# Synchronising the Pool engine's sample-mask setup with its later work in a two-layer mixing and feed-forward kernel

A Trainium2 kernel in raw Bass, reviewed for correctness before it was run.

## The reference

~~~python
import numpy as np
import jax
import jax.numpy as jnp
def _softmax(x, axis=-1):
    return jax.nn.softmax(x, axis=axis)
def _gelu(x):
    return jax.nn.gelu(x, approximate=True)
def _silu(x):
    return jax.nn.silu(x)
def _sigmoid(x):
    return jax.nn.sigmoid(x)
def _layernorm(x, axis=-1, eps=1e-05):
    m = jnp.mean(x, axis=axis, keepdims=True)
    v = jnp.var(x, axis=axis, keepdims=True)
    return (x - m) / jnp.sqrt(v + eps)
def _scatter_add(tgt, idx, src, axis=0):
    return tgt.at[idx].add(src)
def _segment_sum(src, seg, n):
    return jax.ops.segment_sum(src, seg, n)
kernel_name = 'mk_adaln_ffn_d2_seqx_r8_b0f2a8'
def setup_inputs(seed: int=0):
    np.random.seed(seed)
    _w = jnp.asarray
    def _rec_inputs():
        import jax
        import jax.numpy as jnp
        _rk = jax.random.key(seed)
        x = -7.109e-05 + 0.9999 * jax.random.normal(jax.random.fold_in(_rk, 1), (128, 32, 512), jnp.float32)
        _lenS = 32 - jax.random.randint(jax.random.fold_in(_rk, 7), (128,), 0, max(1, 32 // 4) + 1, jnp.int32)
        _lenS2 = 32 - jax.random.randint(jax.random.fold_in(_rk, 8), (128,), 0, max(1, 32 // 4) + 1, jnp.int32)
        itok_B_0_15 = jax.random.randint(jax.random.fold_in(_rk, 11), (128,), 0, 16, jnp.int32)
        itok_B_0_30 = jax.random.randint(jax.random.fold_in(_rk, 12), (128,), 0, 31, jnp.int32)
        return (x, itok_B_0_15, itok_B_0_30)
    x, itok_B_0_15, itok_B_0_30 = _rec_inputs()
    def _L0_cond_setup():
        import jax, jax.numpy as jnp
        import numpy as np
        B, C, T = (64, 32, 512)
        S, D = (16, 32)
        key = jax.random.key(seed)
        k1, k2, k3 = jax.random.split(key, 3)
        x = jax.random.normal(k1, (B, C, T), dtype=jnp.float32)
        condition = jax.random.randint(k2, (B,), 0, S, dtype=jnp.int64)
        bound = float(np.sqrt(6.0 / C))
        weights = jax.random.uniform(k3, (S, C, D), dtype=jnp.float32, minval=-bound, maxval=bound)
        return {'x': x, 'condition': condition, 'weights': weights}
    _L0_cond_all = _L0_cond_setup()
    _L0_cond_in = {k: v for k, v in _L0_cond_all.items() if k in ('weights',)}
    del _L0_cond_all
    def _L0_ffn_setup():
        import math
        import jax, jax.numpy as jnp
        import numpy as np
        SCALING = 16.0 / 32.0
        def real_fourier_orthogonal_multiply(c):
            n = c.shape[-1]
            sqrt_n = math.sqrt(n)
            pair_scale = math.sqrt(n / 2.0)
            max_f = (n - 1) // 2
            work = c.astype(jnp.float32)
            dc = (work[..., 0] * sqrt_n)[..., None].astype(jnp.complex64)
            cos = work[..., 1:1 + 2 * max_f:2] * pair_scale
            sin = work[..., 2:2 + 2 * max_f:2] * pair_scale
            mid = (cos - 1j * sin).astype(jnp.complex64)
            parts = [dc, mid]
            if n % 2 == 0:
                parts.append((work[..., -1] * sqrt_n)[..., None].astype(jnp.complex64))
            spectrum = jnp.concatenate(parts, axis=-1)
            return jnp.fft.irfft(spectrum, n=n, axis=-1).astype(c.dtype)
        key = jax.random.key(seed)
        ks = jax.random.split(key, 9)
        B, S, D_in, D_out, R0, R1, E = (4, 256, 512, 512, 32, 8, 3)
        x = jax.random.normal(ks[0], (B, S, D_in), dtype=jnp.float32)
        W_base = jax.random.normal(ks[1], (D_out, D_in), dtype=jnp.float32) * 0.02
        b_base = jax.random.normal(ks[2], (D_out,), dtype=jnp.float32) * 0.02
        enc0 = jax.random.normal(ks[3], (R0, D_in), dtype=jnp.float32) * 0.02
        enc1 = jax.random.normal(ks[4], (R1, D_in), dtype=jnp.float32) * 0.02
        coefs0 = jax.random.normal(ks[5], (E, D_out, R0), dtype=jnp.float32) * 0.02
        coefs1 = jax.random.normal(ks[6], (E, D_out, R1), dtype=jnp.float32) * 0.02
        mask0 = jax.random.randint(ks[7], (E, D_out, R0), 0, 2).astype(bool)
        mask1 = jax.random.randint(ks[8], (E, D_out, R1), 0, 2).astype(bool)
        return dict(x=x, W_base=W_base, b_base=b_base, enc0=enc0, enc1=enc1, coefs0=coefs0, coefs1=coefs1, mask0=mask0, mask1=mask1)
    _L0_ffn_all = _L0_ffn_setup()
    _L0_ffn_in = {k: v for k, v in _L0_ffn_all.items() if k in ('W_base', 'b_base', 'enc0', 'enc1', 'coefs0', 'coefs1', 'mask0', 'mask1')}
    del _L0_ffn_all
    def _L1_cond_setup():
        import jax, jax.numpy as jnp
        import numpy as np
        B, C, D, T, S = (64, 32, 32, 512, 32)
        key = jax.random.key(seed)
        k1, k2, k3 = jax.random.split(key, 3)
        x = jax.random.normal(k1, (B, C, T), dtype=jnp.float32)
        subjects = jax.random.randint(k2, (B,), 0, S, dtype=jnp.int64)
        weights = jax.random.normal(k3, (S, C, D), dtype=jnp.float32) * (1.0 / np.sqrt(C))
        return {'x': x, 'subjects': subjects, 'weights': weights}
    _L1_cond_all = _L1_cond_setup()
    _L1_cond_in = {k: v for k, v in _L1_cond_all.items() if k in ('weights',)}
    del _L1_cond_all
    def _L1_ffn_setup():
        import jax, jax.numpy as jnp
        import numpy as np
        import math
        IN_DIM = 512
        FEATURES = 512
        BATCH, SEQ = (8, 256)
        key = jax.random.key(seed)
        kx, kk = jax.random.split(key)
        x = jax.random.normal(kx, (BATCH, SEQ, IN_DIM), dtype=jnp.float32)
        kernel = jax.random.randint(kk, (IN_DIM, FEATURES), 0, 2) > 0
        scale = jnp.asarray(1.0 / math.sqrt(IN_DIM), dtype=jnp.float32)
        return {'x': x, 'kernel': kernel, 'scale': scale}
    _L1_ffn_all = _L1_ffn_setup()
    _L1_ffn_in = {k: v for k, v in _L1_ffn_all.items() if k in ('kernel', 'scale')}
    del _L1_ffn_all
    return {'x': x, 'itok_B_0_15': itok_B_0_15, 'itok_B_0_30': itok_B_0_30, 'L0_cond_weights': _L0_cond_in['weights'], 'L0_ffn_W_base': _L0_ffn_in['W_base'], 'L0_ffn_b_base': _L0_ffn_in['b_base'], 'L0_ffn_enc0': _L0_ffn_in['enc0'], 'L0_ffn_enc1': _L0_ffn_in['enc1'], 'L0_ffn_coefs0': _L0_ffn_in['coefs0'], 'L0_ffn_coefs1': _L0_ffn_in['coefs1'], 'L0_ffn_mask0': _L0_ffn_in['mask0'], 'L0_ffn_mask1': _L0_ffn_in['mask1'], 'L1_cond_weights': _L1_cond_in['weights'], 'L1_ffn_kernel': _L1_ffn_in['kernel'], 'L1_ffn_scale': _L1_ffn_in['scale']}
def reference(x, itok_B_0_15, itok_B_0_30, L0_cond_weights, L0_ffn_W_base, L0_ffn_b_base, L0_ffn_enc0, L0_ffn_enc1, L0_ffn_coefs0, L0_ffn_coefs1, L0_ffn_mask0, L0_ffn_mask1, L1_cond_weights, L1_ffn_kernel, L1_ffn_scale):
    import jax
    import jax.numpy as jnp
    def _L0_cond_ref(x, condition, weights):
        import jax, jax.numpy as jnp
        import numpy as np
        B, C, T = (64, 32, 512)
        S, D = (16, 32)
        W = weights[condition]
        return jnp.einsum('bct,bcd->bdt', x, W)
    def _L0_ffn_ref(x, W_base, b_base, enc0, enc1, coefs0, coefs1, mask0, mask1):
        import math
        import jax, jax.numpy as jnp
        import numpy as np
        SCALING = 16.0 / 32.0
        def real_fourier_orthogonal_multiply(c):
            n = c.shape[-1]
            sqrt_n = math.sqrt(n)
            pair_scale = math.sqrt(n / 2.0)
            max_f = (n - 1) // 2
            work = c.astype(jnp.float32)
            dc = (work[..., 0] * sqrt_n)[..., None].astype(jnp.complex64)
            cos = work[..., 1:1 + 2 * max_f:2] * pair_scale
            sin = work[..., 2:2 + 2 * max_f:2] * pair_scale
            mid = (cos - 1j * sin).astype(jnp.complex64)
            parts = [dc, mid]
            if n % 2 == 0:
                parts.append((work[..., -1] * sqrt_n)[..., None].astype(jnp.complex64))
            spectrum = jnp.concatenate(parts, axis=-1)
            return jnp.fft.irfft(spectrum, n=n, axis=-1).astype(c.dtype)
        base = jnp.einsum('bsd,od->bso', x, W_base) + b_base
        e0 = jnp.einsum('bsd,rd->bsr', x, enc0)
        e1 = jnp.einsum('bsd,rd->bsr', x, enc1)
        w0 = coefs0 * mask0.astype(coefs0.dtype)
        w1 = coefs1 * mask1.astype(coefs1.dtype)
        decoded = jnp.einsum('bsr,eor->ebso', e0, w0) + jnp.einsum('bsr,eor->ebso', e1, w1)
        transformed = real_fourier_orthogonal_multiply(decoded)
        update = transformed.sum(axis=0)
        return base + update * SCALING
    def _L1_cond_ref(x, subjects, weights):
        import jax, jax.numpy as jnp
        import numpy as np
        B, C, D, T, S = (64, 32, 32, 512, 32)
        w = weights[subjects]
        return jnp.einsum('bct,bcd->bdt', x, w)
    def _L1_ffn_ref(x, kernel, scale):
        import jax, jax.numpy as jnp
        import numpy as np
        import math
        IN_DIM = 512
        FEATURES = 512
        BATCH, SEQ = (8, 256)
        w = kernel.astype(x.dtype) * 2.0 - 1.0
        return scale * jnp.einsum('bsi,if->bsf', x, w)
    x = x + _L0_ffn_ref(_L0_cond_ref(x, itok_B_0_15, L0_cond_weights), L0_ffn_W_base, L0_ffn_b_base, L0_ffn_enc0, L0_ffn_enc1, L0_ffn_coefs0, L0_ffn_coefs1, L0_ffn_mask0, L0_ffn_mask1)
    x = x + _L1_ffn_ref(_L1_cond_ref(x, itok_B_0_30, L1_cond_weights), L1_ffn_kernel, L1_ffn_scale)
    return x
_drawn_inputs = setup_inputs
def setup_inputs(seed=0):
    import zlib
    import numpy as np
    out = dict(_drawn_inputs(seed))
    spreads = {}
    factors = {'L0_ffn_b_base': 3.453, 'L0_ffn_enc1': 3.061, 'L0_ffn_coefs1': 3.163}
    for name, (base, spread) in spreads.items():
        noise = np.random.default_rng([zlib.crc32(name.encode()), seed]).standard_normal(out[name].shape)
        drawn = base * np.exp(spread * noise) if base else spread * noise
        out[name] = jnp.asarray(drawn.astype(out[name].dtype))
    for name, factor in factors.items():
        out[name] = (out[name] * factor).astype(out[name].dtype)
    return out
~~~

## The kernel before

This version failed with a data race:

~~~text
RaceCondition: Serialization hazard (Pool instruction with Q7 core 0 writing SBUF partitions 32-47 then Pool instruction with Q7 core 2 writing SBUF partitions 32-47): the earlier instruction is Pool instruction #12 and engine Pool is only synchronized with Pool instructions through #10 when the current instruction issues; two Q7 cores both reading, or both writing, the same 16 SBUF partitions at the same time can corrupt data and hang the Pool engine (seen on trn2 hardware). Make the Pool engine wait for the earlier instruction's completion before it issues the current one.
Earlier instruction:
I-173 :  PL Memset out=[dt.float32@sample_mask_set+129:[[4, 32], [1, 1]]] mode=Const constant=1065353216  update:S[mask_ready]++1
Current instruction:
I-192 :  PL TensorTensor wait:S[x_loaded0]>=16 out=[dt.float32@x1_set:[[2048, 128], [1, 512]]] in=[dt.float32@x_in_set:[[2048, 128], [1, 512]], dt.float32@bias_set:[[512, 128], [1, 512]]] op=AluOpType.add  update:S[biased]++1
~~~

~~~python
from contextlib import ExitStack
import numpy as np
import concourse.bass as bass
from concourse import mybir
from concourse.bass import IndirectOffsetOnAxis
P = 128
SAMPLES, C, T = 128, 32, 512
PER_TILE = P // C
TILES = SAMPLES // PER_TILE
CHUNKS = T // P
KINDS0, KINDS1 = 16, 32
EXPERTS, R0, R1 = 3, 32, 8
R = R0 + R1
HALF = T // 2
QUARTER = T // 4 + 1
ENC_LOW = P // 2
SCALING = 16.0 / 32.0
LAYERS = 2
RING = 4
PAIR = 2
TURNS = TILES // RING
def fourier_basis():
    t = np.arange(QUARTER, dtype=np.float64)
    f = np.empty((T, QUARTER), np.float64)
    f[0] = 1.0 / np.sqrt(T)
    for k in range(1, (T - 1) // 2 + 1):
        angle = 2.0 * np.pi * ((k * t) % T) / T
        f[2 * k - 1] = np.sqrt(2.0 / T) * np.cos(angle)
        f[2 * k] = np.sqrt(2.0 / T) * np.sin(angle)
    f[T - 1] = np.where(t % 2 == 0, 1.0, -1.0) / np.sqrt(T)
    return np.ascontiguousarray(f.reshape(P, CHUNKS, QUARTER).astype(np.float32))
def build(nc, x, x_t, kinds_in, mix0, w_base, b_base, enc, coefs, masks,
          mix1, sign_bits, scale, basis, out):
    f32, f32r, u8 = mybir.dt.float32, mybir.dt.float32r, mybir.dt.uint8
    i32, u32 = mybir.dt.int32, mybir.dt.uint32
    ALU, ACT = mybir.AluOpType, mybir.ActivationFunctionType
    bf16 = mybir.dt.bfloat16
    x_tiles = x.rearrange("(n s) c t -> n (s c) t", s=PER_TILE)
    xt_tiles = x_t
    out_tiles = out.rearrange("(n s) c t -> n (s c) t", s=PER_TILE)
    mix_rows = [mix.rearrange("k c d -> (k c) d") for mix in (mix0, mix1)]
    ctx = ExitStack()
    with ctx:
        def sb(name, shape, dt):
            return ctx.enter_context(nc.sbuf_tensor(name, shape, dt))
        def bank(name):
            return ctx.enter_context(nc.psum_tensor(name, [P, T], f32))
        def sem(name):
            return ctx.enter_context(nc.semaphore(name))
        kinds = sb("kinds", [P, TILES, LAYERS], i32)
        channel = sb("channel", [P, 1], i32)
        partition = sb("partition", [P, 1], i32)
        row_of = sb("row_of", [P, TILES, LAYERS], i32)
        row_now = sb("row_now", [P, RING, LAYERS], i32)
        gathered = sb("gathered", [P, RING, LAYERS, C], f32)
        sample_mask = sb("sample_mask", [P, PER_TILE], f32)
        blocks = sb("blocks", [P, RING, LAYERS, P], f32)
        parts0 = sb("parts0", [P, RING, 2, P], f32r)
        idle = sb("idle", [P, T], bf16)
        w_sb = sb("w_sb", [P, CHUNKS, T], f32)
        basis_sb = sb("basis_sb", [P, CHUNKS, QUARTER], f32)
        coefs_sb = sb("coefs_sb", [P, EXPERTS, CHUNKS, R], f32)
        masks_sb = sb("masks_sb", [P, EXPERTS, CHUNKS, R], u8)
        masked = sb("masked", [P, EXPERTS, CHUNKS, R], f32)
        pair = sb("pair", [P, CHUNKS, R], f32)
        decode = sb("decode", [P, CHUNKS + 2, 2, ENC_LOW], f32)
        enc_sb = sb("enc_sb", [ENC_LOW, T], f32)
        enc_parts = sb("enc_parts", [P, T], f32r)
        constant2 = sb("constant2", [P, 1], f32)
        sines = sb("sines", [P, 2, QUARTER], f32)
        spectrum = sb("spectrum", [P, T], f32)
        spectrum_high = sb("spectrum_high", [P, T], f32r)
        spectrum_low = sb("spectrum_low", [P, T], f32r)
        bits_sb = sb("bits_sb", [P, CHUNKS, T], u8)
        a_high = sb("a_high", [P, CHUNKS, T], f32r)
        a_low = sb("a_low", [P, CHUNKS, T], f32r)
        b_sign = sb("b_sign", [P, CHUNKS, T], f32r)
        ident = sb("ident", [P, P], f32)
        bias = sb("bias", [P, T], f32)
        scale_sb = sb("scale_sb", [P, 1], f32)
        warm = sb("warm", [P, 1], f32)
        x_in = sb("x_in", [P, RING, T], f32)
        xt_in = sb("xt_in", [P, RING, T], f32)
        x1 = sb("x1", [P, RING, T], f32)
        xt_high = sb("xt_high", [P, PAIR, T], f32r)
        xt_low = sb("xt_low", [P, PAIR, T], f32r)
        z_high = sb("z_high", [P, PAIR, T], f32r)
        z_low = sb("z_low", [P, PAIR, T], f32r)
        y_high = sb("y_high", [P, PAIR, T], f32r)
        y_low = sb("y_low", [P, PAIR, T], f32r)
        z_ps = [bank(f"z_ps{k}") for k in range(PAIR)]
        f0_ps, f1_ps = bank("f0_ps"), bank("f1_ps")
        a_ps = [bank(f"a_ps{k}") for k in range(CHUNKS)]
        y_ps = a_ps[2:4]
        halves = [slice(half * T // 2, (half + 1) * T // 2) for half in range(2)]
        end_ps = [a_ps[half][:, 0:T // 2] for half in range(2)]
        sine_ps = [sums[:, 0:QUARTER] for sums in (z_ps)]
        cosine_ps = [sums[:, 0:QUARTER] for sums in (f1_ps, f0_ps)]
        kinds_loaded, partition_ready, channel_ready, row_of_ready = (
            sem("kinds_loaded"), sem("partition_ready"), sem("channel_ready"), sem("row_of_ready"))
        mask_zero, mask_ready, idle_zero = sem("mask_zero"), sem("mask_ready"), sem("idle_zero")
        w_loaded = [sem(f"w_loaded{c}") for c in range(CHUNKS)]
        basis_loaded = sem("basis_loaded")
        coefs_loaded, masks_loaded = sem("coefs_loaded"), sem("masks_loaded")
        enc_loaded, bits_loaded, bias_loaded, scale_loaded = (
            sem("enc_loaded"), sem("bits_loaded"), sem("bias_loaded"), sem("scale_loaded"))
        ident_zero, ident_ready = sem("ident_zero"), sem("ident_ready")
        masked_ready, pair_ready, decode_ready = sem("masked_ready"), sem("pair_ready"), sem("decode_ready")
        enc_zero, decode_zero = sem("enc_zero"), sem("decode_zero")
        negated, sines_done, cosines_done, sines_ready = (
            sem("negated"), sem("sines_done"), sem("cosines_done"), sem("sines_ready"))
        constant_ready, quarters_ready = sem("constant_ready"), sem("quarters_ready")
        enc_high_ready, enc_low_ready = sem("enc_high_ready"), sem("enc_low_ready")
        spectrum_high_ready, spectrum_low_ready = sem("spectrum_high_ready"), sem("spectrum_low_ready")
        a_done, a_high_ready, a_low_ready, b_ready = sem("a_done"), sem("a_high_ready"), sem("a_low_ready"), sem("b_ready")
        x_loaded = [sem(f"x_loaded{s}") for s in range(RING)]
        xt_loaded = [sem(f"xt_loaded{s}") for s in range(RING)]
        stored = [sem(f"stored{s}") for s in range(RING)]
        rows_gathered = [sem(f"rows_gathered{s}") for s in range(RING)]
        rows_named, blocks_ready, mix_high_ready, mix_low_ready = (
            sem("rows_named"), sem("blocks_ready"), sem("mix_high_ready"), sem("mix_low_ready"))
        ended, biased = sem("ended"), sem("biased")
        xt_high_ready, xt_low_ready, fed0 = sem("xt_high_ready"), sem("xt_low_ready"), sem("fed0")
        z_high_ready, z_low_ready, mixed0, x1_ready = (
            sem("z_high_ready"), sem("z_low_ready"), sem("mixed0"), sem("x1_ready"))
        mixed1, y_high_ready, y_low_ready, fed1, out_ready = (
            sem("mixed1"), sem("y_high_ready"), sem("y_low_ready"), sem("fed1"), sem("out_ready"))
        block = ctx.enter_context(nc.Block())
        def load_w(queue, c):
            queue.dma_start(w_sb[:, c, :], w_base[c * P:(c + 1) * P, :]).then_inc(w_loaded[c], 16)
        @block.sync
        def _(sp):
            sp.dma_start(coefs_sb[:, :, :, :], coefs).then_inc(coefs_loaded, 16)
            sp.dma_start(basis_sb[:, :, :], basis).then_inc(basis_loaded, 16)
            for c in range(CHUNKS - 1):
                load_w(sp, c)
            sp.dma_start(xt_in[:, 1, :], xt_tiles[1]).then_inc(xt_loaded[1], 16)
            sp.dma_start(bias[:, :], b_base.partition_broadcast(P)).then_inc(bias_loaded, 16)
            sp.dma_start(x_in[:, 0, :], x_tiles[0]).then_inc(x_loaded[0], 16)
            sp.dma_start(xt_in[:, 2, :], xt_tiles[2]).then_inc(xt_loaded[2], 16)
            sp.dma_start(bits_sb[:, :, :], sign_bits.rearrange("(c p) f -> p c f", p=P)).then_inc(bits_loaded, 16)
            sp.dma_start(scale_sb[:, :], scale.partition_broadcast(P)).then_inc(scale_loaded, 16)
            for slot in range(1, RING):
                sp.dma_start(x_in[:, slot, :], x_tiles[slot]).then_inc(x_loaded[slot], 16)
            sp.dma_start(xt_in[:, 3, :], xt_tiles[3]).then_inc(xt_loaded[3], 16)
            def load(tile, slot):
                sp.wait_ge(xt_low_ready, tile - RING + 1)
                sp.dma_start(xt_in[:, slot, :], xt_tiles[bass.ds(tile, 1)].rearrange("a p t -> (a p) t")
                             ).then_inc(xt_loaded[slot], 16)
                sp.wait_ge(biased, tile - RING + 1)
                sp.dma_start(x_in[:, slot, :], x_tiles[bass.ds(tile, 1)].rearrange("a p t -> (a p) t")
                             ).then_inc(x_loaded[slot], 16)
            def store(tile, slot):
                sp.wait_ge(out_ready, tile + 1)
                sp.dma_start(out_tiles[bass.ds(tile, 1)].rearrange("a p t -> (a p) t"), x1[:, slot, :]
                             ).then_inc(stored[slot], 16)
            with sp.Fori(0, TURNS - 1) as turn:
                for u in range(RING):
                    load(turn * RING + u + RING, u)
                    store(turn * RING + u, u)
            for tile in range(TILES - RING, TILES - 1):
                store(tile, tile % RING)
            for half, columns in enumerate(halves):
                sp.wait_ge(out_ready, TILES + half)
                sp.dma_start(out_tiles[TILES - 1][:, columns], x1[:, (TILES - 1) % RING, columns]).then_inc(ended, 16)
            for slot in range(RING):
                sp.wait_ge(stored[slot], 16 * len(range(slot, TILES - 1, RING)))
            sp.wait_ge(ended, 32)
        @block.gpsimd
        def _(pool):
            nc.gpsimd.memset(enc_sb[0:ENC_LOW, :], 0.0).then_inc(enc_zero, 1)
            nc.gpsimd.iota(partition[:, :], pattern=[[0, 1]], base=0, channel_multiplier=1).then_inc(partition_ready, 1)
            nc.gpsimd.memset(ident[:, :], 0.0).then_inc(ident_zero, 1)
            pool.wait_ge(ident_zero, 1)
            nc.gpsimd.affine_select(out=ident[:, :], in_=ident[:, :], compare_op=ALU.not_equal, fill=1.0, base=0,
                                    pattern=[[-1, P]], channel_multiplier=1).then_inc(ident_ready, 1)
            nc.gpsimd.memset(sample_mask[:, :], 0.0).then_inc(mask_zero, 1)
            pool.wait_ge(mask_zero, 1)
            for j in range(PER_TILE):
                nc.gpsimd.memset(sample_mask[j * C:(j + 1) * C, j:j + 1], 1.0).then_inc(mask_ready, 1)
            def gather(rows, slot):
                for layer in range(LAYERS):
                    nc.gpsimd.indirect_dma_start(gathered[:, slot, layer, :], None, mix_rows[layer],
                                                 IndirectOffsetOnAxis(rows[:, layer:layer + 1].bitcast(u32), 0)
                                                 ).then_inc(rows_gathered[slot], 16)
            def add_bias(slot, turn):
                pool.wait_ge(x_loaded[slot], 16 * turn + 16)
                nc.gpsimd.tensor_tensor(out=x1[:, slot, :], in0=x_in[:, slot, :], in1=bias[:, :],
                                        op=ALU.add).then_inc(biased, 1)
            def name_rows(tile, slot):
                nc.gpsimd.tensor_copy(row_now[:, slot, :], row_of[:, bass.ds(tile, 1), :].rearrange("p a l -> p (a l)")
                                      ).then_inc(rows_named, 1)
            def spread(tile, slot, turn, recycled=True):
                pool.wait_ge(rows_gathered[slot], 16 * LAYERS * (turn + 1))
                if recycled:
                    pool.wait_ge(mixed1, tile - RING + 1)
                    pool.wait_ge(mix_low_ready, tile - RING + 1)
                nc.gpsimd.tensor_tensor(out=blocks[:, slot, :, :].rearrange("p l (s d) -> p l s d", s=PER_TILE),
                                        in0=gathered[:, slot, :, :].unsqueeze(2).to_broadcast([P, LAYERS, PER_TILE, C]),
                                        in1=sample_mask[:, :].unsqueeze(1).unsqueeze(3).to_broadcast([P, LAYERS, PER_TILE, C]),
                                        op=ALU.mult).then_inc(blocks_ready, 1)
            def prepare(tile, slot, turn, recycled=True, more=True, bias_too=True, spread_too=True):
                if spread_too:
                    spread(tile, slot, turn, recycled=recycled)
                if more:
                    name_rows(tile + RING, slot)
                    pool.wait_ge(rows_named, tile + 1)
                    pool.wait_ge(blocks_ready, tile + 1)
                if recycled:
                    pool.wait_ge(stored[slot], 16 * turn)
                if not more:
                    pool.wait_ge(xt_low_ready, min(tile + 2, TILES))
                if bias_too:
                    add_bias(slot, turn)
                if more:
                    gather(row_now[:, slot, :], slot)
            pool.wait_ge(row_of_ready, 1)
            gather(row_of[:, 0, :], 0)
            gather(row_of[:, 1, :], 1)
            pool.wait_ge(bias_loaded, 16)
            pool.wait_ge(xt_low_ready, 1)
            add_bias(0, 0)
            pool.wait_ge(mask_ready, PER_TILE)
            spread(0, 0, 0, recycled=False)
            gather(row_of[:, 2, :], 2)
            gather(row_of[:, 3, :], 3)
            spread(1, 1, 0, recycled=False)
            pool.wait_ge(xt_low_ready, 3)
            add_bias(1, 0)
            for slot in range(RING):
                prepare(slot, slot, 0, recycled=False, bias_too=(slot >= 2), spread_too=(slot >= 2))
            with pool.Fori(1, TURNS - 1) as turn:
                for slot in range(RING):
                    prepare(turn * RING + slot, slot, turn)
            for tile in range((TURNS - 1) * RING, TILES):
                prepare(tile, tile % RING, tile // RING, more=(tile + RING < TILES))
        @block.scalar
        def _(act):
            act.dma_start(masks_sb[:, :, :, :], masks).then_inc(masks_loaded, 16)
            act.dma_start(kinds[:, :, :], kinds_in).then_inc(kinds_loaded, 16)
            act.wait_ge(enc_zero, 1)
            act.dma_start(enc_sb[0:R, :], enc).then_inc(enc_loaded, 16)
            load_w(act, CHUNKS - 1)
            act.dma_start(xt_in[:, 0, :], xt_tiles[0]).then_inc(xt_loaded[0], 16)
            act.wait_ge(idle_zero, 1)
            nc.scalar.activation(warm[:, :], idle[:, 0:1], ACT.Copy)
            def high_mix(tile, slot, recycled=True):
                act.wait_ge(blocks_ready, tile + 1)
                if recycled:
                    act.wait_ge(mixed0, tile - RING + 1)
                nc.scalar.activation(parts0[:, slot, 0, :], blocks[:, slot, 0, :], ACT.Copy).then_inc(mix_high_ready, 1)
            def high_xt(tile, slot, turn, recycled=True):
                act.wait_ge(xt_loaded[slot], 16 * turn + 16)
                if recycled:
                    act.wait_ge(fed0, tile - 1)
                nc.scalar.activation(xt_high[:, slot % PAIR, :], xt_in[:, slot, :], ACT.Copy).then_inc(xt_high_ready, 1)
            def high_z(tile, slot, recycled=True):
                act.wait_ge(fed0, tile + 1)
                if recycled:
                    act.wait_ge(mixed0, tile - 1)
                nc.scalar.activation(z_high[:, slot % PAIR, :], z_ps[slot % PAIR][:, :], ACT.Copy).then_inc(z_high_ready, 1)
            def high_y(tile, slot, recycled=True):
                act.wait_ge(mixed1, tile + 1)
                if recycled:
                    act.wait_ge(fed1, tile - 1)
                nc.scalar.activation(y_high[:, slot % PAIR, :], y_ps[slot % PAIR][:, :], ACT.Copy).then_inc(y_high_ready, 1)
            def spectrum_side(half):
                act.wait_ge(quarters_ready, 2 * half + 2)
                nc.scalar.activation(spectrum_high[:, halves[half]], spectrum[:, halves[half]], ACT.Copy, scale=SCALING
                                     ).then_inc(spectrum_high_ready, 1)
            act.wait_ge(enc_loaded, 16)
            nc.scalar.activation(enc_parts[0:ENC_LOW, :], enc_sb[:, :], ACT.Copy).then_inc(enc_high_ready, 1)
            for n in range(2):
                act.wait_ge(sines_done, n + 1)
                nc.scalar.activation(sines[:, n, :], sine_ps[n], ACT.Copy).then_inc(sines_ready, 1)
            spectrum_side(0)
            spectrum_side(1)
            high_xt(0, 0, 0, recycled=False)
            for k in range(CHUNKS):
                act.wait_ge(a_done, k + 1)
                nc.scalar.activation(a_high[:, k, :], a_ps[k][:, :], ACT.Copy).then_inc(a_high_ready, 1)
            high_xt(1, 1, 0, recycled=False)
            high_mix(0, 0, recycled=False)
            high_z(0, 0, recycled=False)
            high_xt(2, 2, 0)
            high_mix(1, 1, recycled=False)
            high_z(1, 1, recycled=False)
            def step(tile, u, turn, early=False, new=True):
                high_y(tile, u, recycled=not early or u >= PAIR)
                high_mix(tile + 2, (u + 2) % RING, recycled=not early or u >= 2)
                if new:
                    high_xt(tile + 3, (u + 3) % RING, turn + (u + 3) // RING)
                high_z(tile + 2, (u + 2) % RING)
            for u in range(RING):
                step(u, u, 0, early=True)
            with act.Fori(1, TURNS - 1) as turn:
                for u in range(RING):
                    step(turn * RING + u, u, turn)
            step(TILES - 4, 0, TURNS - 1)
            step(TILES - 3, 1, TURNS - 1, new=False)
            high_y(TILES - 2, 2)
            high_y(TILES - 1, 3)
        @block.vector
        def _(dve):
            nc.vector.memset(idle[:, :], 0.0).then_inc(idle_zero, 1)
            nc.vector.memset(decode[:, :, :, :], 0.0).then_inc(decode_zero, 1)
            dve.wait_ge(partition_ready, 1)
            nc.vector.tensor_scalar(channel[:, :], partition[:, :], C - 1, None, ALU.bitwise_and).then_inc(channel_ready, 1)
            dve.wait_ge(coefs_loaded, 16)
            dve.wait_ge(masks_loaded, 16)
            nc.vector.tensor_tensor(out=masked[:, :, :, :], in0=coefs_sb[:, :, :, :], in1=masks_sb[:, :, :, :], op=ALU.mult).then_inc(masked_ready, 1)
            dve.wait_ge(masked_ready, 1)
            nc.vector.tensor_tensor(out=pair[:, :, :], in0=masked[:, 0, :, :], in1=masked[:, 1, :, :], op=ALU.add).then_inc(pair_ready, 1)
            dve.wait_ge(pair_ready, 1)
            dve.wait_ge(decode_zero, 1)
            for copy in range(2):
                nc.vector.tensor_tensor(out=decode[:, 0:CHUNKS, copy, 0:R], in0=pair[:, :, :], in1=masked[:, 2, :, :], op=ALU.add).then_inc(decode_ready, 1)
            dve.wait_ge(decode_ready, 2)
            nc.vector.tensor_scalar(decode[:, CHUNKS:, :, 0:R], decode[:, 1:3, :, 0:R], -1.0, None, ALU.mult).then_inc(negated, 1)
            dve.wait_ge(channel_ready, 1)
            dve.wait_ge(kinds_loaded, 16)
            nc.vector.tensor_scalar(row_of[:, :, :], kinds[:, :, :], float(C), channel[:, :], ALU.mult, ALU.add).then_inc(row_of_ready, 1)
            def low_xt(tile, slot, recycled=True):
                dve.wait_ge(xt_high_ready, tile + 1)
                if recycled:
                    dve.wait_ge(fed0, tile - 1)
                nc.vector.tensor_tensor(out=xt_low[:, slot % PAIR, :], in0=xt_in[:, slot, :],
                                        in1=xt_high[:, slot % PAIR, :].bitcast(f32), op=ALU.subtract).then_inc(xt_low_ready, 1)
            def low_mix(tile, slot):
                dve.wait_ge(mix_high_ready, tile + 1)
                nc.vector.tensor_tensor(out=parts0[:, slot, 1, :], in0=blocks[:, slot, 0, :],
                                        in1=parts0[:, slot, 0, :].bitcast(f32), op=ALU.subtract).then_inc(mix_low_ready, 1)
            dve.wait_ge(enc_high_ready, 1)
            nc.vector.tensor_tensor(out=enc_parts[ENC_LOW:, :], in0=enc_sb[:, :], in1=enc_parts[0:ENC_LOW, :].bitcast(f32),
                                    op=ALU.subtract).then_inc(enc_low_ready, 1)
            dve.wait_ge(sines_ready, 1)
            nc.vector.tensor_scalar(constant2[:, :], sines[:, 0, 0:1], 2.0, None, ALU.mult).then_inc(constant_ready, 1)
            dve.wait_ge(constant_ready, 1)
            dve.wait_ge(cosines_done, 1)
            nc.vector.tensor_tensor(out=spectrum[:, 0:QUARTER], in0=cosine_ps[0], in1=sines[:, 0, :], op=ALU.add).then_inc(quarters_ready, 1)
            dve.wait_ge(cosines_done, 2)
            dve.wait_ge(sines_ready, 2)
            nc.vector.scalar_tensor_tensor(out=spectrum[:, HALF:QUARTER - 1:-1], in0=cosine_ps[1][:, 0:QUARTER - 1], scalar=constant2[:, :],
                                           in1=sines[:, 1, 0:QUARTER - 1], op0=ALU.add, op1=ALU.subtract).then_inc(quarters_ready, 1)
            nc.vector.tensor_tensor(out=spectrum[:, HALF + 1:HALF + QUARTER], in0=cosine_ps[1][:, 1:QUARTER], in1=sines[:, 1, 1:QUARTER],
                                    op=ALU.add).then_inc(quarters_ready, 1)
            nc.vector.scalar_tensor_tensor(out=spectrum[:, T - 1:HALF + QUARTER - 1:-1], in0=cosine_ps[0][:, 1:QUARTER - 1], scalar=constant2[:, :],
                                           in1=sines[:, 0, 1:QUARTER - 1], op0=ALU.add, op1=ALU.subtract).then_inc(quarters_ready, 1)
            for half, columns in enumerate(halves):
                dve.wait_ge(spectrum_high_ready, half + 1)
                nc.vector.scalar_tensor_tensor(out=spectrum_low[:, columns], in0=spectrum[:, columns], scalar=SCALING,
                                               in1=spectrum_high[:, columns].bitcast(f32), op0=ALU.mult, op1=ALU.subtract
                                               ).then_inc(spectrum_low_ready, 1)
            def low_z(tile, slot, recycled=True):
                dve.wait_ge(z_high_ready, tile + 1)
                if recycled:
                    dve.wait_ge(mixed0, tile - 1)
                nc.vector.tensor_tensor(out=z_low[:, slot % PAIR, :], in0=z_ps[slot % PAIR][:, :],
                                        in1=z_high[:, slot % PAIR, :].bitcast(f32), op=ALU.subtract).then_inc(z_low_ready, 1)
            def low_y(tile, slot, recycled=True):
                dve.wait_ge(y_high_ready, tile + 1)
                if recycled:
                    dve.wait_ge(fed1, tile - 1)
                nc.vector.tensor_tensor(out=y_low[:, slot % PAIR, :], in0=y_ps[slot % PAIR][:, :],
                                        in1=y_high[:, slot % PAIR, :].bitcast(f32), op=ALU.subtract).then_inc(y_low_ready, 1)
            def residual0(tile, slot):
                dve.wait_ge(biased, tile + 1)
                dve.wait_ge(mixed0, tile + 1)
                nc.vector.tensor_tensor(out=x1[:, slot, :], in0=f0_ps[:, :], in1=x1[:, slot, :],
                                        op=ALU.add).then_inc(x1_ready, 1)
            def residual1(tile, slot):
                dve.wait_ge(fed1, tile + 1)
                nc.vector.scalar_tensor_tensor(out=x1[:, slot, :], in0=f1_ps[:, :], scalar=scale_sb[:, 0:1],
                                               in1=x1[:, slot, :], op0=ALU.mult, op1=ALU.add).then_inc(out_ready, 1)
            low_xt(0, 0, recycled=False)
            for k in range(CHUNKS):
                dve.wait_ge(a_high_ready, k + 1)
                nc.vector.tensor_tensor(out=a_low[:, k, :], in0=a_ps[k][:, :], in1=a_high[:, k, :].bitcast(f32),
                                        op=ALU.subtract).then_inc(a_low_ready, 1)
            low_xt(1, 1, recycled=False)
            low_mix(0, 0)
            dve.wait_ge(bits_loaded, 16)
            nc.vector.tensor_scalar(b_sign[:, :, :], bits_sb[:, :, :], 2.0, -1.0, ALU.mult, ALU.add).then_inc(b_ready, 1)
            low_z(0, 0, recycled=False)
            low_xt(2, 2)
            low_mix(1, 1)
            low_z(1, 1, recycled=False)
            residual0(0, 0)
            dve.wait_ge(scale_loaded, 16)
            def step(tile, u, early=False):
                low_y(tile, u, recycled=not early or u >= PAIR)
                low_mix(tile + 2, (u + 2) % RING)
                low_xt(tile + 3, (u + 3) % RING)
                low_z(tile + 2, (u + 2) % RING)
                residual1(tile, u)
                residual0(tile + 1, (u + 1) % RING)
            for u in range(RING):
                step(u, u, early=True)
            with dve.Fori(1, TURNS - 1) as turn:
                for u in range(RING):
                    step(turn * RING + u, u)
            step(TILES - 4, 0)
            low_y(TILES - 3, 1)
            low_mix(TILES - 1, 3)
            residual0(TILES - 2, 2)
            low_z(TILES - 1, 3)
            residual1(TILES - 3, 1)
            residual0(TILES - 1, 3)
            low_y(TILES - 2, 2)
            low_y(TILES - 1, 3)
            residual1(TILES - 2, 2)
            for half, columns in enumerate(halves):
                dve.wait_ge(fed1, TILES + half)
                nc.vector.scalar_tensor_tensor(out=x1[:, (TILES - 1) % RING, columns], in0=end_ps[half], scalar=scale_sb[:, 0:1],
                                               in1=x1[:, (TILES - 1) % RING, columns], op0=ALU.mult, op1=ALU.add).then_inc(out_ready, 1)
        @block.tensor
        def _(pe):
            pe.wait_ge(idle_zero, 1)
            def warm_up(count, to=f0_ps):
                for _ in range(count):
                    nc.tensor.matmul(to[:, :], idle[:, 0:P], idle[:, :], start=True, stop=True)
            def turn_w(c, first=False):
                pe.wait_ge(w_loaded[c], 16)
                for k in range(CHUNKS):
                    nc.tensor.matmul(a_ps[k][:, c * P:(c + 1) * P], w_sb[:, c, k * P:(k + 1) * P], ident[:, :],
                                     start=first, stop=False, is_transpose=True, skip_group_check=True)
            warm_up(13)
            pe.wait_ge(decode_ready, 2)
            pe.wait_ge(basis_loaded, 16)
            def of_basis(to, first, second):
                nc.tensor.matmul(to, decode[:, first, :, :], basis_sb[:, first, :], start=True, stop=False)
                return nc.tensor.matmul(to, decode[:, second, :, :], basis_sb[:, (1, 2)[second - CHUNKS] if second >= CHUNKS else second, :],
                                        start=False, stop=True)
            of_basis(sine_ps[0], 0, 2).then_inc(sines_done, 1)
            pe.wait_ge(negated, 1)
            of_basis(sine_ps[1], 0, 5).then_inc(sines_done, 1)
            of_basis(cosine_ps[0], 3, 1).then_inc(cosines_done, 1)
            of_basis(cosine_ps[1], 3, 4).then_inc(cosines_done, 1)
            pe.wait_ge(ident_ready, 1)
            turn_w(0, first=True)
            turn_w(1)
            pe.wait_ge(sines_ready, 1)
            warm_up(2, z_ps[0])
            turn_w(CHUNKS - 1)
            warm_up(2, z_ps[0])
            turn_w(2)
            def high_sum(k):
                nc.tensor.matmul(a_ps[k][:, :], enc_parts[:, k * P:(k + 1) * P], spectrum_high[:, :],
                                 start=False, stop=False, skip_group_check=True)
            def low_sum(k):
                nc.tensor.matmul(a_ps[k][:, :], enc_parts[0:ENC_LOW, k * P:(k + 1) * P], spectrum_low[0:ENC_LOW, :],
                                 start=False, stop=True, skip_group_check=True).then_inc(a_done, 1)
            pe.wait_ge(enc_low_ready, 1)
            pe.wait_ge(spectrum_high_ready, 2)
            for k in range(CHUNKS - 1):
                high_sum(k)
            pe.wait_ge(spectrum_low_ready, 2)
            for k in range(CHUNKS - 1):
                low_sum(k)
            high_sum(CHUNKS - 1)
            low_sum(CHUNKS - 1)
            def feed0_part(slot, xt, a, k, start=False, stop=False):
                for half, columns in enumerate(halves):
                    last = nc.tensor.matmul(z_ps[slot % PAIR][:, columns], xt[:, slot % PAIR, k * P:(k + 1) * P], a[:, k, columns],
                                            start=(start and half == 0), stop=stop, skip_group_check=True)
                return last
            def feed0_begin(tile, slot, early=False, first=False):
                pe.wait_ge(xt_high_ready, tile + 1)
                if not early:
                    pe.wait_ge(z_low_ready, tile - 1)
                for k in (0, 1):
                    if first:
                        pe.wait_ge(a_low_ready, k + 1)
                    for a in (a_high, a_low):
                        feed0_part(slot, xt_high, a, k, start=(k == 0 and a is a_high))
                pe.wait_ge(xt_low_ready, tile + 1)
                for k in (0, 1):
                    feed0_part(slot, xt_low, a_high, k)
            def feed0_end(slot, first=False):
                for k in (2, 3):
                    if first:
                        pe.wait_ge(a_low_ready, k + 1)
                    feed0_part(slot, xt_low, a_high, k)
                    for a in (a_high, a_low):
                        last = feed0_part(slot, xt_high, a, k, stop=(k == 3 and a is a_low))
                last.then_inc(fed0, 1)
            def mix0(tile, slot, first=False):
                pe.wait_ge(mix_low_ready, tile + 1)
                pe.wait_ge(z_high_ready, tile + 1)
                if not first:
                    pe.wait_ge(x1_ready, tile)
                for part in range(2):
                    nc.tensor.matmul(f0_ps[:, :], parts0[:, slot, part, :], z_high[:, slot % PAIR, :],
                                     start=(part == 0), stop=False)
                pe.wait_ge(z_low_ready, tile + 1)
                nc.tensor.matmul(f0_ps[:, :], parts0[:, slot, 0, :], z_low[:, slot % PAIR, :],
                                 start=False, stop=True).then_inc(mixed0, 1)
            def mix1(tile, slot, early=False):
                pe.wait_ge(x1_ready, tile + 1)
                pe.wait_ge(blocks_ready, tile + 1)
                if not early:
                    pe.wait_ge(y_low_ready, tile - 1)
                for k in range(CHUNKS):
                    last = nc.tensor.matmul(y_ps[slot % PAIR][:, k * P:(k + 1) * P], x1[:, slot, k * P:(k + 1) * P],
                                            blocks[:, slot, 1, :], start=True, stop=True)
                last.then_inc(mixed1, 1)
            def feed1(tile, slot, to=f1_ps[:, :], columns=slice(0, T)):
                pe.wait_ge(y_high_ready, tile + 1)
                for k in range(CHUNKS):
                    nc.tensor.matmul(to, y_high[:, slot % PAIR, k * P:(k + 1) * P], b_sign[:, k, columns],
                                     start=(k == 0), stop=False)
                pe.wait_ge(y_low_ready, tile + 1)
                for k in range(CHUNKS):
                    last = nc.tensor.matmul(to, y_low[:, slot % PAIR, k * P:(k + 1) * P], b_sign[:, k, columns],
                                            start=False, stop=(k == CHUNKS - 1))
                last.then_inc(fed1, 1)
            feed0_begin(0, 0, early=True, first=True)
            feed0_end(0, first=True)
            feed0_begin(1, 1, early=True)
            feed0_end(1)
            mix0(0, 0, first=True)
            def step(tile, u, early=False, last=False):
                feed0_begin(tile + 2, (u + 2) % RING)
                mix1(tile, u, early=early)
                if last:
                    mix0(tile + 1, (u + 1) % RING)
                feed0_end((u + 2) % RING)
                if early and u == 0:
                    pe.wait_ge(b_ready, 1)
                else:
                    pe.wait_ge(out_ready, tile)
                feed1(tile, u)
                if not last:
                    mix0(tile + 1, (u + 1) % RING)
            for u in range(RING):
                step(u, u, early=(u < PAIR))
            with pe.Fori(1, TURNS - 1) as turn:
                for u in range(RING):
                    step(turn * RING + u, u)
            step(TILES - 4, 0)
            step(TILES - 3, 1, last=True)
            mix0(TILES - 1, 3)
            mix1(TILES - 2, 2)
            mix1(TILES - 1, 3)
            pe.wait_ge(out_ready, TILES - 2)
            feed1(TILES - 2, 2)
            for half in range(2):
                feed1(TILES - 1, 3, end_ps[half], halves[half])
INPUTS = ["x", "x_t", "kinds", "L0_cond_weights", "L0_ffn_W_base", "L0_ffn_b_base", "enc", "coefs", "masks",
          "L1_cond_weights", "L1_ffn_kernel", "L1_ffn_scale"]
def by_partition(per_rank0, per_rank1):
    both = np.concatenate([np.asarray(per_rank0), np.asarray(per_rank1)], axis=2)
    return both.reshape(EXPERTS, P, CHUNKS, R).transpose(1, 0, 2, 3)
def kinds_by_partition(kind0, kind1):
    both = np.stack([np.asarray(k).reshape(TILES, PER_TILE) for k in (kind0, kind1)], axis=2)
    return np.repeat(both.transpose(1, 0, 2), C, axis=0)
def kernel(**inputs):
    import concourse.bacc as bacc
    from concourse.bass_utils import run_bass_kernel_spmd
    nc = bacc.Bacc("TRN2", target_bir_lowering=False, num_devices=1)
    inputs["x_t"] = np.asarray(inputs["x"]).reshape(TILES, P, CHUNKS, P).transpose(0, 3, 2, 1).reshape(TILES, P, T)
    inputs["kinds"] = kinds_by_partition(inputs["itok_B_0_15"], inputs["itok_B_0_30"])
    inputs["enc"] = np.concatenate([inputs["L0_ffn_enc0"], inputs["L0_ffn_enc1"]])
    inputs["coefs"] = by_partition(inputs["L0_ffn_coefs0"], inputs["L0_ffn_coefs1"])
    inputs["masks"] = by_partition(inputs["L0_ffn_mask0"], inputs["L0_ffn_mask1"])
    arrays = {name: np.ascontiguousarray(inputs[name]) for name in INPUTS}
    arrays["fourier_basis"] = fourier_basis()
    args = [nc.dram_tensor(f"in_{name}", a.shape, mybir.dt.from_np(a.dtype), kind="ExternalInput").ap()
            for name, a in arrays.items()]
    out = nc.dram_tensor("out_x", (SAMPLES, C, T), mybir.dt.float32, kind="ExternalOutput").ap()
    build(nc, *args, out)
    result = run_bass_kernel_spmd(nc, [{f"in_{name}": a for name, a in arrays.items()}], core_ids=[0])
    return result.results[0]["out_x"]
~~~

## The change

The kernel streams 32 tiles of four samples through two layers of per-sample channel mixing and feed-forward, with hand-written semaphores over a ring of four slots. This version moves the Pool engine's wait on the four sample-mask writes to directly after those writes. Every later Pool instruction, whichever Q7 core serves a given group of partitions, then starts with the mask finished. The later wait just before the first `spread` is dropped, because the earlier one covers it.

~~~diff
--- before.py
+++ after.py
@@ -177,8 +177,9 @@
             nc.gpsimd.memset(sample_mask[:, :], 0.0).then_inc(mask_zero, 1)
             pool.wait_ge(mask_zero, 1)
             for j in range(PER_TILE):
                 nc.gpsimd.memset(sample_mask[j * C:(j + 1) * C, j:j + 1], 1.0).then_inc(mask_ready, 1)
+            pool.wait_ge(mask_ready, PER_TILE)
             def gather(rows, slot):
                 for layer in range(LAYERS):
                     nc.gpsimd.indirect_dma_start(gathered[:, slot, layer, :], None, mix_rows[layer],
                                                  IndirectOffsetOnAxis(rows[:, layer:layer + 1].bitcast(u32), 0)
@@ -219,9 +220,8 @@
             gather(row_of[:, 1, :], 1)
             pool.wait_ge(bias_loaded, 16)
             pool.wait_ge(xt_low_ready, 1)
             add_bias(0, 0)
-            pool.wait_ge(mask_ready, PER_TILE)
             spread(0, 0, 0, recycled=False)
             gather(row_of[:, 2, :], 2)
             gather(row_of[:, 3, :], 3)
             spread(1, 1, 0, recycled=False)
~~~

## The check

The check is the build for the chip, then a run in the instruction-level simulator with its race detector on. The run must end, and the outputs must be finite and agree with the reference within bounds. The ways it can end:

A. it passes
B. a data race: two accesses to the same memory (SBUF, PSUM or DRAM) that nothing orders, a PSUM bank conflict among them
C. a semaphore race: a wait that different increments can meet, or an increment or clear that is not ordered with a wait and can change what the wait sees
D. deadlock or hang: instructions wait on each other for ever, whether the build finds the cycle, the simulator stops, or the run times out
E. NaN or inf turns up in an output or on the way
F. wrong values: finite, but they differ from the reference by more than the check allows
G. a read of memory that was never written or still holds another tile's data, or an access out of bounds
H. the build refuses the kernel: no space, an operand or instruction that the hardware rules do not allow, or a check of the builder such as low-precision accumulation
I. the chip stops the program with an error

## The review, before the run

**The changed area.** The reported pair was a mask memset starting at partition 32, where Q7 core 0 writes partitions 32-47, and `add_bias(0, 0)`, where core 2 writes them. `pool.wait_ge(mask_ready, PER_TILE)` now follows the loop of memsets. Four memsets each add 1 and the wait asks for 4, so it cannot pass early. Nothing else increments `mask_ready`.
- The four memsets cover disjoint 32-partition bands. `pool.wait_ge(mask_zero, 1)` orders them after the full-tile zero; the report agrees ("through #10").
- All other Pool compute starts at partition 0, so core k always serves partitions 16k to 16k+15.
- `spread` still reads `sample_mask` after the wait, in the same queue. The wait depends only on Pool's own memsets, so it cannot close a cycle.

**Pool after that point.**
- `gather` reads `row_now` after `rows_named >= tile+1`. It overwrites `gathered[slot]` after `blocks_ready >= tile+1`.
- `rows_gathered[slot]` rises by 32 per turn, and the wait is `16 * LAYERS * (turn + 1)`. Tile 4 waits for 64 after two gather pairs.
- `blocks[slot]` is rewritten after `mixed1` and `mix_low_ready` reach tile-3, so PE, ACT and DVE have finished with it.
- `x1[slot]` is rewritten after `stored[slot] >= 16*turn`.

**Rings elsewhere.**
- `xt_in` reloads after `xt_low_ready`, and `low_xt` itself follows `high_xt`. `x_in` reloads after `biased`.
- The `xt_high`/`xt_low` pairs are guarded by `fed0 >= tile-1`, `z_high`/`z_low` by `mixed0 >= tile-1`, and `y_high`/`y_low` by `fed1 >= tile-1`. The unguarded early calls are first uses.
- `parts0` is guarded by `mixed0 >= tile-3` on ACT, and through `mix_high_ready` on DVE.

**PSUM.**
- `z_ps` is refilled after `z_low_ready >= tile-1`. ACT and DVE reads of one bank are serial through `z_high_ready`.
- `y_ps` is `a_ps[2:4]`. `mix1(0)` follows PE's waits on `a_low_ready` 3 and 4.
- `f0_ps` is guarded by `x1_ready >= tile`, and `f1_ps` by `out_ready >= tile`.
- `feed0_part` starts only on half 0. That clears the written-bits of the whole bank, so half 1 overwrites correctly.
- The final halves use `a_ps[0]` and `a_ps[1]`, so DVE reads one bank while PE writes the other.

**Counts at the tail.**
- `fed1` reaches 31 after tile 30, then 32 and 33. DVE waits for 32 and 33, and SP waits for `out_ready` 32 and 33.
- `stored` ends at 128, 128, 128 and 112, which matches `len(range(slot, TILES - 1, RING))`. `ended` reaches 32.
- Pool's tail wait `min(tile + 2, TILES)` asks for 30, 31, 32, 32. `low_xt(29)`, `low_xt(30)` and `low_xt(31)` run in DVE steps 26, 27 and 28. Each comes before the `residual0` that needs that bias.

**Deadlock at the start.** Pool waits for `xt_low_ready` 1 before `spread(0)`, and DVE reaches `low_xt(0)` before it needs any block. Pool waits for 3 only after `spread(1)`. `low_mix(1)` comes after `low_xt(2)` and needs only `spread(1)`. There is no cycle.

**Numerics.** The quarter symmetries hold: 129+128+128+127 = 512 columns, with `constant2` restoring the DC term where the sine changes sign. The enc/spectrum, feed0 and mix0 high/low products drop only low×low. `b_sign` is exactly ±1. `enc_sb` and `decode` are zeroed before their partial fills.

**Least trusted place.** `gather` is issued on Pool and followed by `add_bias` or `spread` with no wait on that gather. If the detector counted index reads by Q7 cores 0-1 as touching other cores' partitions, a hazard could appear that the earlier report masked. The report named only the memset, which came earlier, so it does not settle this. The index reads are ordered after their writers by `row_of_ready` and `rows_named`, and the only known offender has a non-zero start partition.

The build is unchanged in kind, and the previous run had already passed the build and most of the setup.

Chances: A 83, B 8, C 1, D 2, E 1, F 3, G 1, H 1, I 0.

Forecast: A

## The result

The version passed the check. It also gave the right result on a Trainium2 chip.

## Why

The two printed versions differ by one Pool wait. The earlier one failed on a Q7 hazard and this one passes, so the position of that wait decides the case.

**The mask and the bias add.** The report named a `Memset` at `sample_mask_set+129`. With four elements per row, 129 is partition 32, column 1, which is the write for `j` = 1. It is Pool instruction #12, so `j` = 0 is #11 and the full zero is #10. That agrees with "only synchronized with Pool instructions through #10", since the last wait on Pool's own memsets was `pool.wait_ge(mask_zero, 1)`.

By the report, core 0 writes partitions 32-47 for this memset, while core 2 writes them in `add_bias(0, 0)`, which starts at partition 0. The Trainium skill's "GPSIMD Engine Reference" says that consecutive Pool instructions are no barrier between Q7 cores. Queue order was therefore not enough, although the two write different tensors.

Now `pool.wait_ge(mask_ready, PER_TILE)` stands right after the four memsets, each of which adds 1. Only a count of 4 covers `j` = 3 as well. In the failed version the same wait stood one instruction too late, after `add_bias(0, 0)`. A wait for a smaller count would leave a memset uncovered (not run).

**Why no other Pool compute needs a new wait.** The other Pool compute outputs start at partition 0: `partition`, `ident`, `row_now`, `x1`, `blocks`, and `enc_sb[0:ENC_LOW, :]`. So do the inputs. A given core then serves the same partitions each time. The full zero of `sample_mask` overlaps the offset memsets, and `pool.wait_ge(mask_zero, 1)` separates them. Without that wait, the same kind of hazard would be expected (not run).

**The new wait cannot hang.** Its four increments come from memsets ahead of it in the same queue. The removed wait before `spread(0, 0, 0, recycled=False)` asked for the same count later in the same queue, and nothing lowers `mask_ready` between.

**Gather buffers.** `spread` waits for `16 * LAYERS * (turn + 1)`, which is both gathers of its turn. In the looped trips this wait also shows that the previous gather has finished with `row_now[slot]` before `name_rows` rewrites it. `pool.wait_ge(blocks_ready, tile + 1)` holds the next gather until `gathered[slot]` has been read. Dropping `LAYERS` from the count would let `spread` run with gathers still in flight (not run).

**PSUM written-bits.** `feed0_part` uses `start=(start and half == 0)`. The first matmul clears the bits of the whole bank, so half 1 overwrites and later products add. Starting on both halves would clear the bits of half 0, and its next product would overwrite the partial sum (not run). `mix1` starts each of its four column chunks, which is harmless because each chunk is a single matmul.

**Numerics.** In layer 0 the enc/spectrum, feed0 and mix0 products split their operands into high and low parts and keep three of four products; the basis products run in f32. Layer 1 mixes in f32, and its sign matrix is exactly ±1. The outputs met the bounds.

**What is not settled.** No run shows whether the wait could stand later, just before `add_bias(0, 0)`. No run isolates how the detector treats the gathers' index reads; the pass shows only that nothing was reported for them here.

## On a chip

The version gave the right result on a Trainium2 chip, so no difference from the simulator is shown. One correct run does not by itself exclude a timing-dependent race between Q7 cores; that the cores are not held in step rests on the skill page "GPSIMD Engine Reference", and that this pair is now ordered rests on the wait in the code.

## The review in hindsight

The forecast of A was right. The deciding step was "All other Pool compute starts at partition 0, so core k always serves partitions 16k to 16k+15." It turned one reported pair into a check of every Pool compute instruction, and showed that the offset memsets were the only compute writes whose core-to-partition mapping differs. With the count of four increments against a wait for 4, and the remark that the wait "depends only on Pool's own memsets", it closed both the reported race and the possible hang at the new wait.

The place trusted least, the index reads of `gather`, raised nothing. The review correctly said that the earlier report could not settle it. The tail count of `min(tile + 2, TILES)` against `low_xt(29)` to `low_xt(31)` was worked with real numbers and holds. No real flaw stands out.

## What to carry to other kernels

When a Pool instruction starts at a partition other than 0, check which Q7 core serves each group of 16 partitions and compare it with the Pool instructions before and after it, even when they touch different tensors. After moving a wait earlier in one queue, check that all its increments come from instructions that can finish without it.
